# Two-part column accumulation on the Vector engine with a second progress semaphore, and a batched load of the chunk offsets

A Trainium2 kernel in raw Bass, reviewed for correctness before it was run.

## The reference

~~~python
import numpy as np
import jax
import jax.numpy as jnp
def _softmax(x, axis=-1):
    return jax.nn.softmax(x, axis=axis)
def _gelu(x):
    return jax.nn.gelu(x, approximate=True)
def _silu(x):
    return jax.nn.silu(x)
def _sigmoid(x):
    return jax.nn.sigmoid(x)
def _layernorm(x, axis=-1, eps=1e-05):
    m = jnp.mean(x, axis=axis, keepdims=True)
    v = jnp.var(x, axis=axis, keepdims=True)
    return (x - m) / jnp.sqrt(v + eps)
def _scatter_add(tgt, idx, src, axis=0):
    return tgt.at[idx].add(src)
def _segment_sum(src, seg, n):
    return jax.ops.segment_sum(src, seg, n)
kernel_name = 'mk_gnn_preln_d2_gnn_r8_f8fe67'
def setup_inputs(seed: int=0):
    np.random.seed(seed)
    _w = jnp.asarray
    def _rec_inputs():
        import jax
        import jax.numpy as jnp
        _gk = jax.random.key(seed)
        x = -0.0003713 + 1 * jax.random.normal(jax.random.fold_in(_gk, 1), (6250, 256), jnp.float32)
        src = jax.random.randint(jax.random.fold_in(_gk, 2), (100000,), 0, 6250, jnp.int32)
        dst = jax.random.randint(jax.random.fold_in(_gk, 3), (100000,), 0, 6250, jnp.int32)
        _o = jnp.argsort(dst, stable=True)
        src = src[_o]
        dst = dst[_o]
        edge_type_2 = jax.random.randint(jax.random.fold_in(_gk, 13), (100000,), 0, 2, jnp.int32)
        return (x, src, dst, edge_type_2)
    x, src, dst, edge_type_2 = _rec_inputs()
    def _L0_gnn_setup():
        import jax, jax.numpy as jnp
        import numpy as np
        N, E, D, L = (6250, 200000, 256, 3)
        EPS = 1e-05
        key = jax.random.key(seed)
        ks = jax.random.split(key, 10)
        x = jax.random.normal(ks[0], (N, D), dtype=jnp.float32)
        edge_index = jax.random.randint(ks[1], (2, E), 0, N, dtype=jnp.int32)
        mask_embed = jax.random.normal(ks[2], (D,), dtype=jnp.float32)
        s = 1.0 / np.sqrt(D)
        Wl = jax.random.normal(ks[3], (L, D, D), dtype=jnp.float32) * s
        Wr = jax.random.normal(ks[4], (L, D, D), dtype=jnp.float32) * s
        b = jax.random.normal(ks[5], (L, D), dtype=jnp.float32) * 0.01
        gamma = 1.0 + 0.1 * jax.random.normal(ks[6], (L, D), dtype=jnp.float32)
        beta = 0.1 * jax.random.normal(ks[7], (L, D), dtype=jnp.float32)
        rmean = 0.1 * jax.random.normal(ks[8], (L, D), dtype=jnp.float32)
        rvar = 0.5 + jax.random.uniform(ks[9], (L, D), dtype=jnp.float32)
        return {'x': x, 'edge_index': edge_index, 'mask_embed': mask_embed, 'Wl': Wl, 'Wr': Wr, 'b': b, 'gamma': gamma, 'beta': beta, 'rmean': rmean, 'rvar': rvar}
    _L0_gnn_all = _L0_gnn_setup()
    _L0_gnn_in = {k: v for k, v in _L0_gnn_all.items() if k in ('mask_embed', 'Wl', 'Wr', 'b', 'gamma', 'beta', 'rmean', 'rvar')}
    del _L0_gnn_all
    def _L1_gnn_setup():
        import jax, jax.numpy as jnp
        import numpy as np
        N_NODES = 1250
        N_EDGES = 40000
        D = 256
        D_OUT = 256
        NUM_REL = 2
        key = jax.random.key(seed)
        ks = jax.random.split(key, 16)
        s = 1.0 / np.sqrt(D)
        inp = {}
        inp['feat'] = jax.random.normal(ks[0], (N_NODES, D), dtype=jnp.float32)
        inp['src'] = jax.random.randint(ks[1], (N_EDGES,), 0, N_NODES, dtype=jnp.int32)
        inp['dst'] = jax.random.randint(ks[2], (N_EDGES,), 0, N_NODES, dtype=jnp.int32)
        inp['rel'] = jax.random.randint(ks[3], (N_EDGES,), 0, NUM_REL, dtype=jnp.int32)
        inp['W_rel'] = jax.random.normal(ks[4], (NUM_REL, D, D), dtype=jnp.float32) * s
        inp['b_rel'] = jax.random.normal(ks[5], (NUM_REL, D), dtype=jnp.float32) * s
        inp['W_ih'] = jax.random.normal(ks[6], (4 * D, D), dtype=jnp.float32) * s
        inp['b_ih'] = jax.random.normal(ks[7], (4 * D,), dtype=jnp.float32) * s
        inp['b_hh'] = jax.random.normal(ks[8], (4 * D,), dtype=jnp.float32) * s
        h = D // 2
        inp['W1'] = jax.random.normal(ks[9], (h, D), dtype=jnp.float32) * s
        inp['b1'] = jax.random.normal(ks[10], (h,), dtype=jnp.float32) * s
        inp['W2'] = jax.random.normal(ks[11], (h, h), dtype=jnp.float32) * (1.0 / np.sqrt(h))
        inp['b2'] = jax.random.normal(ks[12], (h,), dtype=jnp.float32) * (1.0 / np.sqrt(h))
        inp['W3'] = jax.random.normal(ks[13], (D_OUT, h), dtype=jnp.float32) * (1.0 / np.sqrt(h))
        inp['b3'] = jax.random.normal(ks[14], (D_OUT,), dtype=jnp.float32) * (1.0 / np.sqrt(h))
        return inp
    _L1_gnn_all = _L1_gnn_setup()
    _L1_gnn_in = {k: v for k, v in _L1_gnn_all.items() if k in ('W_rel', 'b_rel', 'W_ih', 'b_ih', 'b_hh', 'W1', 'b1', 'W2', 'b2', 'W3', 'b3')}
    del _L1_gnn_all
    return {'x': x, 'src': src, 'dst': dst, 'edge_type_2': edge_type_2, 'L0_gnn_mask_embed': _L0_gnn_in['mask_embed'], 'L0_gnn_Wl': _L0_gnn_in['Wl'], 'L0_gnn_Wr': _L0_gnn_in['Wr'], 'L0_gnn_b': _L0_gnn_in['b'], 'L0_gnn_gamma': _L0_gnn_in['gamma'], 'L0_gnn_beta': _L0_gnn_in['beta'], 'L0_gnn_rmean': _L0_gnn_in['rmean'], 'L0_gnn_rvar': _L0_gnn_in['rvar'], 'L1_gnn_W_rel': _L1_gnn_in['W_rel'], 'L1_gnn_b_rel': _L1_gnn_in['b_rel'], 'L1_gnn_W_ih': _L1_gnn_in['W_ih'], 'L1_gnn_b_ih': _L1_gnn_in['b_ih'], 'L1_gnn_b_hh': _L1_gnn_in['b_hh'], 'L1_gnn_W1': _L1_gnn_in['W1'], 'L1_gnn_b1': _L1_gnn_in['b1'], 'L1_gnn_W2': _L1_gnn_in['W2'], 'L1_gnn_b2': _L1_gnn_in['b2'], 'L1_gnn_W3': _L1_gnn_in['W3'], 'L1_gnn_b3': _L1_gnn_in['b3']}
def reference(x, src, dst, edge_type_2, L0_gnn_mask_embed, L0_gnn_Wl, L0_gnn_Wr, L0_gnn_b, L0_gnn_gamma, L0_gnn_beta, L0_gnn_rmean, L0_gnn_rvar, L1_gnn_W_rel, L1_gnn_b_rel, L1_gnn_W_ih, L1_gnn_b_ih, L1_gnn_b_hh, L1_gnn_W1, L1_gnn_b1, L1_gnn_W2, L1_gnn_b2, L1_gnn_W3, L1_gnn_b3):
    import jax
    import jax.numpy as jnp
    def _L0_gnn_ref(x, edge_index, mask_embed, Wl, Wr, b, gamma, beta, rmean, rvar):
        import jax, jax.numpy as jnp
        import numpy as np
        N, E, D, L = (6250, 200000, 256, 3)
        EPS = 1e-05
        src, dst = (edge_index[0], edge_index[1])
        h = x.at[0].set(mask_embed)
        deg = jax.ops.segment_sum(jnp.ones((src.shape[0],), h.dtype), dst, num_segments=N)
        deg = jnp.maximum(deg, 1.0)[:, None]
        for i in range(L):
            agg = jax.ops.segment_sum(h[src], dst, num_segments=N) / deg
            z = agg @ Wl[i] + b[i] + h @ Wr[i]
            z = (z - rmean[i]) * jax.lax.rsqrt(rvar[i] + EPS) * gamma[i] + beta[i]
            if i != L - 1:
                z = jax.nn.relu(z)
            z = z + h
            h = z
        return h
    def _L1_gnn_ref(feat, src, dst, rel, W_rel, b_rel, W_ih, b_ih, b_hh, W1, b1, W2, b2, W3, b3):
        import jax, jax.numpy as jnp
        import numpy as np
        N_NODES = 1250
        N_EDGES = 40000
        D = 256
        D_OUT = 256
        NUM_REL = 2
        n_nodes = feat.shape[0]
        S = feat[src]
        def edge_nn(x, W, b):
            h = jax.nn.relu(x @ W.T + b)
            return jax.nn.relu(h @ W.T + b)
        msgs = jnp.zeros_like(S)
        for r in range(W_rel.shape[0]):
            msgs = jnp.where((rel == r)[:, None], edge_nn(S, W_rel[r], b_rel[r]), msgs)
        agg = jax.ops.segment_sum(msgs, dst, num_segments=n_nodes)
        gates = agg @ W_ih.T + b_ih + b_hh
        i, f, g, o = jnp.split(gates, 4, axis=-1)
        c = jax.nn.sigmoid(i) * jnp.tanh(g)
        hn = jax.nn.sigmoid(o) * jnp.tanh(c)
        x = jax.nn.relu(hn @ W1.T + b1)
        x = jax.nn.relu(x @ W2.T + b2)
        return x @ W3.T + b3
    edge_index = jnp.stack([src, dst])
    h = jnp.maximum(_layernorm(x, axis=-1), 0.0)
    x = x + _L0_gnn_ref(h, edge_index, L0_gnn_mask_embed, L0_gnn_Wl, L0_gnn_Wr, L0_gnn_b, L0_gnn_gamma, L0_gnn_beta, L0_gnn_rmean, L0_gnn_rvar)
    h = jnp.maximum(_layernorm(x, axis=-1), 0.0)
    x = x + _L1_gnn_ref(h, src, dst, edge_type_2, L1_gnn_W_rel, L1_gnn_b_rel, L1_gnn_W_ih, L1_gnn_b_ih, L1_gnn_b_hh, L1_gnn_W1, L1_gnn_b1, L1_gnn_W2, L1_gnn_b2, L1_gnn_W3, L1_gnn_b3)
    return x
_drawn_inputs = setup_inputs
def setup_inputs(seed=0):
    import zlib
    import numpy as np
    out = dict(_drawn_inputs(seed))
    spreads = {}
    factors = {'L0_gnn_mask_embed': 6.633,
     'L0_gnn_b': 8.0,
     'L1_gnn_b_rel': 6.422,
     'L1_gnn_b_ih': 64.0,
     'L1_gnn_b_hh': 59.666,
     'L1_gnn_b1': 6.005,
     'L1_gnn_b2': 3.718}
    for name, (base, spread) in spreads.items():
        noise = np.random.default_rng([zlib.crc32(name.encode()), seed]).standard_normal(out[name].shape)
        drawn = base * np.exp(spread * noise) if base else spread * noise
        out[name] = jnp.asarray(drawn.astype(out[name].dtype))
    for name, factor in factors.items():
        out[name] = (out[name] * factor).astype(out[name].dtype)
    return out
~~~

## The kernel before

This version passed the check below.

Parts that the change does not touch are left out, as marked.

~~~python
from contextlib import ExitStack
import concourse.bass as bass
from concourse import mybir
F32 = mybir.dt.float32
I32 = mybir.dt.int32
ALU = mybir.AluOpType
ACT = mybir.ActivationFunctionType
N, E, D = 6250, 100000, 256
P = 128
KD = D // P
TN = 125
TILES = N // TN
EP, EC = 125, E // 125
GROUP = 16
HALF = GROUP // 2
CHUNKS = -(-(E // P + TILES) // GROUP) * GROUP
GROUPS = CHUNKS // GROUP
BLOCKS = -(-CHUNKS // P)
CP = BLOCKS * P
LEAD = GROUPS - TILES
W = D + 1
CROW = CP // 2
PS = 4
LAYERS = 3
EPS = 1e-5
SRC_BITS = 13
DST_SHIFT, REL_SHIFT = SRC_BITS, 2 * SRC_BITS
BIG = float(1 << 20)
XB = 5
assert TN * TILES == N and EP * EC == E and CHUNKS * P >= E + TILES * P and LEAD >= 1
HOOKS = {0: (3, 6), 2: (2, 4, 8, 10, 13), 3: (2, 4, 8, 10, 12)}
def gnn(nc, x, src, dst, rel, mask_embed, Wl, Wr, b, gamma, beta, rmean, rvar,
        WrelT, b_rel, WihT, b_ih, b_hh, W1T, b1, W2T, b2, W3T, b3, out):
    ctx = ExitStack()
    with ctx:
        ctx.enter_context(nc.allow_non_contiguous_dma(reason="bias columns and row ends: a few elements"))
        def sb(name, shape, dt=F32):
            return ctx.enter_context(nc.sbuf_tensor(name, shape, dt))
        def sem(name):
            return ctx.enter_context(nc.semaphore(name))
        rec_dram = nc.dram_tensor("rec_dram", (E + P,), I32, kind="Internal").ap()
        slot_dram = nc.dram_tensor("slot_dram", (CP * P,), I32, kind="Internal").ap()
        H = [nc.dram_tensor(f"h{i}_dram", (N, D), F32, kind="Internal").ap() for i in range(LAYERS)]
        X1 = nc.dram_tensor("x1_dram", (N, D), F32, kind="Internal").ap()
        MSG = nc.dram_tensor("msg_dram", (2 * N, D), F32, kind="Internal").ap()
# ... lines 46 to 71 left out
        dloc = sb("dloc", [P, CP])
        keep = sb("keep", [P, CP])
        toff = sb("toff", [1, CP], I32)
        flags = sb("flags", [1, 2], I32)
        acc = sb("acc", [P, TILES * W])
        rows = sb("rows", [P, GROUP, W])
        onehot = sb("onehot", [P, GROUP, TN])
        idx_st = sb("idx_st", [P, GROUP], I32)
        deg = sb("deg", [P, 2])
        aggn = sb("aggn", [P, D])
# ... lines 82 to 108 left out
        blk = sb("blk", [P, BLOCKS, P], I32)
        xs = sb("xs", [TN, 2, XB, D])
        lns = sb("lns", [TN, XB, 6])
        lnm = sb("lnm", [TN, 2, XB, 3])
        e_tmp = sb("e_tmp", [EP, EC])
        st_pos = sb("st_pos", [EP, 8], I32)
        st_rec = sb("st_rec", [EP, 8], I32)
        ncnt = sb("ncnt", [EP, TILES])
        diag = sb("diag", [TILES, TILES])
        slot0 = sb("slot0", [EP, TILES])
        belong = acc[0:TILES, 0:CP]
        first = acc[0:TILES, CP:2 * CP]
        u_rel = acc[:, 2 * CP:3 * CP].bitcast(I32)
        u_f = acc[:, 3 * CP:6 * CP].rearrange("p (k c) -> p k c", k=3)
        e_scan = u_f[0:EP, 0, 0:EC]
        pos_f = u_f[0:EP, 1, 0:EC]
        pos_i = u_f[0:EP, 2, 0:EC].bitcast(I32)
        hot_i = onehot[:, :, :].rearrange("p a b -> p (a b)").bitcast(I32)
        u_src = hot_i[:, 0:CP]
        u_dst = hot_i[:, CP:2 * CP]
        weights = []
        lay = "l (k p) n -> p l k n"
        weights.append((bn[:, 0, :], rvar.rearrange("l d -> (l d)").partition_broadcast(P)))
        weights.append((bn[:, 1, :], gamma.rearrange("l d -> (l d)").partition_broadcast(P)))
        for k, w in enumerate((b, rmean, beta)):
            weights.append((bnrow[0:1, k, :], w.rearrange("(a l) d -> a (l d)", a=1)))
        weights.append((wl[:, :, :, :], Wl.rearrange(lay, p=P)))
        weights.append((wr[:, :, :, :], Wr.rearrange(lay, p=P)))
        weights.append((wrel[:, :, :, :], WrelT.rearrange(lay, p=P)))
        weights.append((brelc[:, :, :], b_rel.rearrange("r (k p) -> p r k", p=P)))
        weights.append((brelr[:, :, :], b_rel.rearrange("(a r) d -> a r d", a=1)))
        weights.append((wih[:, :, :], WihT.rearrange("(k p) n -> p k n", p=P)))
        weights.append((bihc[:, 0, :], b_ih.rearrange("(c p) -> p c", p=P)))
        weights.append((bihc[:, 1, :], b_hh.rearrange("(c p) -> p c", p=P)))
        weights.append((w1[:, :, :], W1T.rearrange("(k p) n -> p k n", p=P)))
        weights.append((w2[:, :], W2T))
        weights.append((w3[:, :], W3T))
        weights.append((b12[:, 0:1], b1.rearrange("(p a) -> p a", a=1)))
        weights.append((b12[:, 1:2], b2.rearrange("(p a) -> p a", a=1)))
        weights.append((b3r[0:1, :], b3.rearrange("(a d) -> a d", a=1)))
        N_WTS = len(weights)
        N_CONST = 16
        def bank(name):
            return ctx.enter_context(nc.psum_tensor(name, [P, 512], F32))
        ps = [bank(f"ps{i}") for i in range(PS)]
        pA, pB, pC, pD = bank("pA"), bank("pB"), bank("pC"), bank("pD")
        s_const = sem("s_const")
        s_wts = sem("s_wts")
        s_edges = sem("s_edges")
        s_float = sem("s_float")
        s_rec = sem("s_rec")
        s_rec_out = sem("s_rec_out")
        s_dv = sem("s_dv")
        s_pe = sem("s_pe")
        s_blk = sem("s_blk")
        s_flags = sem("s_flags")
        s_fill = sem("s_fill")
        s_posr = sem("s_posr")
        s_stage = sem("s_stage")
        s_scat = sem("s_scat")
        s_scat_all = sem("s_scat_all")
        s_pos = sem("s_pos")
        s_run = sem("s_run")
        s_chunks = sem("s_chunks")
        s_scan = sem("s_scan")
        s_scan_pe = sem("s_scan_pe")
        s_unp = sem("s_unp")
        s_turn = sem("s_turn")
        s_x = [sem("s_x0"), sem("s_x1")]
        s_lnstat = sem("s_lnstat")
        s_lnsq = sem("s_lnsq")
        s_lnr = sem("s_lnr")
        s_lnh = sem("s_lnh")
        s_h0 = [sem("s_h00"), sem("s_h01")]
        s_mask = sem("s_mask")
        s_bn = sem("s_bn")
        s_bnsq = sem("s_bnsq")
        s_table = sem("s_table")
        s_held_v = sem("s_held_v")
        s_held_s = sem("s_held_s")
        s_held_g = sem("s_held_g")
        s_idx = sem("s_idx")
        s_rows = [sem(f"s_rows{u}") for u in range(GROUP)]
        s_hot = sem("s_hot")
        s_sum = sem("s_sum")
        s_acc = sem("s_acc")
        def dense_sems(n):
            names = ("loaded", "xloaded", "deg", "res", "scaled", "tr", "trc", "z", "new", "stored", "stored2",
                     "var", "sd", "rstd", "norm", "trh", "trhc", "y1", "y1c", "y2", "y2c",
                     "gates", "gatec", "cell", "cellt", "hid", "w1", "w1c", "w2", "w2c")
            return {k: sem(f"s_{n}_{k}") for k in names}
        S_IN = dense_sems("in")
        S_LATE = dense_sems("late")
        block = ctx.enter_context(nc.Block())
        BASE = {L: L * TILES for L in range(LAYERS + 1)}
        def sp_dense(sp, L, t, S):
            rw = bass.ds(t * TN, TN)
            n = BASE[L]
            if L < LAYERS:
                sp.dma_start(ht[0:TN, :], H[L][rw, :]).then_inc(S["loaded"], 16)
            else:
                sp.dma_start(xt[0:TN, :], X1[rw, :]).then_inc(S["loaded"], 16)
            if L == LAYERS - 1:
                sp.dma_start(xt[0:TN, :], x[rw, :]).then_inc(S["xloaded"], 16)
            if L < LAYERS - 1:
                sp.wait_ge(S["new"], t + (n + 1))
                sp.dma_start(H[L + 1][rw, :], hn[0:TN, :]).then_inc(S["stored"], 16)
                sp.wait_ge(S["stored"], t * 16 + 16 * (n + 1))
            elif L == LAYERS - 1:
                sp.wait_ge(S["new"], t + (n + 1))
                sp.dma_start(X1[rw, :], x1t[0:TN, :]).then_inc(S["stored"], 16)
                sp.wait_ge(S["y2c"], t + 1)
                sp.wait_ge(S["stored"], t * 16 + 16 * (n + 1))
                sp.dma_start(MSG.rearrange("(r n) d -> n r d", r=2)[rw, :, :], msg[0:TN, :, :])\
                    .then_inc(S["stored2"], 16)
                sp.wait_ge(S["stored2"], t * 16 + 16)
            else:
                sp.wait_ge(S["new"], t + (n + 1))
                sp.dma_start(out[rw, :], hn[0:TN, :]).then_inc(S["stored"], 16)
                sp.wait_ge(S["stored"], t * 16 + 16 * (n + 1))
        def dve_scale(v, L, t, S):
            n = BASE[L]
            a = acc[0:TN, bass.ds(t * W, D)]
            if L < LAYERS:
                v.tensor_scalar(deg[0:TN, 0:1], acc[0:TN, bass.ds(t * W + D, 1)], 1.0, None, ALU.max)\
                    .then_inc(S["deg"], 1)
                v.wait_ge(S["deg"], t * 2 + (2 * n + 1))
                v.reciprocal(deg[0:TN, 1:2], deg[0:TN, 0:1]).then_inc(S["deg"], 1)
                v.wait_ge(S["deg"], t * 2 + (2 * n + 2))
                v.tensor_scalar(aggn[0:TN, :], a, deg[0:TN, 1:2], None, ALU.mult)\
                    .then_inc(S["scaled"], 1)
            else:
                v.tensor_copy(aggn[0:TN, :], a).then_inc(S["scaled"], 1)
        def dve_new(v, L, t, S):
            n = BASE[L]
            v.wait_ge(S["z"], t + (n + 1))
            v.wait_ge(S["loaded"], t * 16 + 16 * (n + 1))
            if L < LAYERS - 1:
                v.scalar_tensor_tensor(hn[0:TN, :], pB[0:TN, 0:D], 0.0, ht[0:TN, :], ALU.max, ALU.add)\
                    .then_inc(S["new"], 1)
            elif L == LAYERS - 1:
                v.tensor_tensor(x1t[0:TN, :], pB[0:TN, 0:D], ht[0:TN, :], ALU.add)\
                    .then_inc(S["res"], 1)
                v.wait_ge(S["res"], t + 1)
                v.wait_ge(S["xloaded"], t * 16 + 16)
                v.tensor_tensor(x1t[0:TN, :], x1t[0:TN, :], xt[0:TN, :], ALU.add)\
                    .then_inc(S["new"], 1)
                v.wait_ge(S["new"], t + (n + 1))
                v.bn_stats(stat[0:TN, 0:6], x1t[0:TN, :]).then_inc(S["var"], 1)
                v.wait_ge(S["var"], t * 2 + 1)
                v.sem_inc(s_held_v, 1)
                v.bn_aggr(stat[0:TN, 6:8], stat[0:TN, 0:6]).then_inc(S["var"], 1)
            else:
                v.tensor_tensor(hn[0:TN, :], pB[0:TN, 0:D], xt[0:TN, :], ALU.add)\
                    .then_inc(S["new"], 1)
        def dve_norm(v, t, S):
            v.wait_ge(S["sd"], t + 1)
            v.reciprocal(stat[0:TN, 9:10], stat[0:TN, 8:9]).then_inc(S["rstd"], 1)
            v.wait_ge(S["rstd"], t + 1)
            v.tensor_scalar(hn[0:TN, :], x1t[0:TN, :], stat[0:TN, 6:7], stat[0:TN, 9:10],
                            ALU.subtract, ALU.mult).then_inc(S["norm"], 1)
        def dve_cell(v, t, S):
            v.wait_ge(S["gatec"], t + 1)
            v.tensor_tensor(cell[:, 0, :, :], gate[:, 0:2, :], gate[:, 2:4, :], ALU.mult)\
                .then_inc(S["cell"], 1)
            v.wait_ge(S["cellt"], t + 1)
            v.tensor_tensor(cell[:, 0, :, :], gate[:, 4:6, :], cell[:, 1, :, :], ALU.mult)\
                .then_inc(S["hid"], 1)
        def act_turned(a, L, t, S):
            a.wait_ge(S["tr"], t + (BASE[L] + 1))
            k = 4 if L < LAYERS else 2
# ... lines 280 to 381 left out
        def _(sp):
# ... lines 383 to 409 left out
            sp.wait_ge(s_flags, 1)
            unsorted = sp.value_load(flags[0:1, 0:1], min_val=0, max_val=1)
            late = sp.value_load(flags[0:1, 1:2], min_val=0, max_val=1)
            with sp.If(unsorted > 0):
                sv = slot_dram.rearrange("(j p c) -> j p c", p=P, c=P)
# ... lines 415 to 430 left out
        def _(g):
# ... lines 432 to 452 left out
            iota(tile_p[:, 1:2], [[0, 1]], 0, W)
            iota(tile_p[:, 2:3], [[0, 1]], GROUP * LEAD, GROUP)
            g.memset(rows[:, :, :], 1.0).then_inc(s_sum, GROUP)
            g.wait_ge(s_flags, 1)
            unsorted = g.value_load(flags[0:1, 0:1], min_val=0, max_val=1)
            late = g.value_load(flags[0:1, 1:2], min_val=0, max_val=1)
            with g.If(unsorted > 0):
                g.wait_ge(s_fill, 16 * BLOCKS)
                with g.Fori(0, EC // 8) as c:
                    g.wait_ge(s_stage, c * 2 + 2)
                    g.sem_inc(s_held_g, 1)
                    for k in range(8):
                        g.indirect_dma_start(
                            slot_dram.rearrange("(n a) -> n a", a=1),
                            bass.IndirectOffsetOnAxis(st_pos[:, k:k + 1], 0),
                            st_rec[:, k:k + 1], None).then_inc(s_scat, 16)
                    g.wait_ge(s_scat, c * 128 + 128)
                    g.nop().then_inc(s_posr, 1)
                g.nop().then_inc(s_scat_all, 1)
            with g.If(unsorted == 0):
                g.wait_ge(s_rec_out, 32)
                for j in range(BLOCKS):
                    g.indirect_dma_start(blk[:, j, :], None, rec_dram.rearrange("(n a) -> n a", a=1),
                                         bass.IndirectOffsetOnAxis(run_start[:, j:j + 1], 0))\
                        .then_inc(s_run, 16)
                g.wait_ge(s_run, 16 * BLOCKS)
                g.nop().then_inc(s_blk, 16)
            g.wait_ge(s_mask, 16)
            for L in range(LAYERS + 1):
                if L > 0:
# ... lines 483 to 485 left out
                    with g.If(late > 0):
                        g.wait_ge(S_LATE["stored"], 16 * BASE[L])
                        if L == LAYERS:
                            g.wait_ge(S_LATE["stored2"], 16 * TILES)
                table = H[L] if L < LAYERS else MSG
                with g.Fori(0, GROUPS) as i:
                    for u in range(GROUP):
                        if u % HALF == 0:
                            g.wait_ge(s_idx, i * 2 + (L * (2 * GROUPS + 1) + u // HALF + 1))
                            g.sem_inc(s_held_g, 1)
                        g.indirect_dma_start(rows[:, u, 0:D], None, table,
                                             bass.IndirectOffsetOnAxis(idx_st[:, u:u + 1], 0))\
                            .then_inc(s_rows[u], 16)
        @block.scalar
        def _(a):
# ... lines 501 to 516 left out
            a.wait_ge(s_flags, 1)
            unsorted = a.value_load(flags[0:1, 0:1], min_val=0, max_val=1)
            late = a.value_load(flags[0:1, 1:2], min_val=0, max_val=1)
            with a.If(unsorted > 0):
                a.wait_ge(s_pos, 1)
                with a.Fori(0, EC // 8) as c:
                    a.wait_ge(s_posr, c + 1)
                    a.copy(st_pos[:, :], pos_i[:, bass.ds(c * 8, 8)]).then_inc(s_stage, 1)
                    a.copy(st_rec[:, :], e_rec[:, bass.ds(c * 8, 8)]).then_inc(s_stage, 1)
            a.wait_ge(s_table, 1)
            for L in range(LAYERS + 1):
                idx = idx0 if L < LAYERS else idx1
                def stage(i, h, L=L, idx=idx):
                    a.wait_ge(s_sum, i * GROUP + (L * CHUNKS + (h + 1) * HALF))
                    a.copy(idx_st[:, h * HALF:(h + 1) * HALF],
                           idx[:, bass.ds(i * GROUP + h * HALF, HALF)]).then_inc(s_idx, 1)
                def early(t, S):
                    act_turned(a, L, t, S)
# ... lines 535 to 538 left out
                def late_part(t, S):
# ... lines 540 to 543 left out
                    if L == LAYERS:
                        act_mlp(a, t, S, 1)
                        act_mlp(a, t, S, 2)
                a.wait_ge(s_sum, L * CHUNKS + GROUP)
                if L > 0:
                    a.wait_ge(s_idx, L * (2 * GROUPS + 1))
# ... lines 550 to 563 left out
        def _(v):
# ... lines 565 to 573 left out
            step(v.memset(cntb[:, TILES:TILES + 1], float(EC)))
            step(v.memset(acc[:, :], 0.0))
            v.wait_ge(s_float, 1)
            step(v.scalar_tensor_tensor(e_tmp[:, 0:EC - 1], e_f[:, 0:EC - 1], 1.0, e_f[:, 1:EC],
                                        ALU.mult, ALU.is_gt, accum_out=bad[:, 0:1]))
            own()
            step(v.tensor_copy(bad[:, 2:3], e_f[:, EC - 1:EC]))
# ... lines 581 to 585 left out
            with v.Fori(0, (TILES - 1) // 7) as c:
                for k in range(7):
                    v.tensor_scalar(e_tmp[:, :], e_f[:, :], bound[0:EP, bass.ds(c * 7 + (k + 1), 1)], 0.0,
                                    ALU.is_lt, ALU.add, accum_out=cntb[:, bass.ds(c * 7 + (k + 1), 1)])\
                        .then_inc(s_dv, 1)
                    v.wait_ge(s_dv, c * 7 + (dv + k + 1))
            dv += TILES - 1
            v.nop().then_inc(s_float, 1)
            step(v.tensor_scalar(e_rec[:, :], e_dst[:, :], DST_SHIFT, None, ALU.logical_shift_left))
            step(v.tensor_scalar(e_rel[:, :], e_rel[:, :], REL_SHIFT, None, ALU.logical_shift_left))
# ... lines 596 to 603 left out
            own()
            step(v.tensor_scalar(tli[:, 0:1], tl[:, 2:3], float(P - 1), None, ALU.add))
            own()
            step(v.tensor_scalar(tli[:, 0:1], tli[:, 0:1], 7, None, ALU.arith_shift_right))
# ... lines 608 to 611 left out
            own()
            step(v.tensor_tensor(tl[:, 5:6], tl[:, 4:5], tl[:, 3:4], ALU.add))
            step(v.scalar_tensor_tensor(vals[:, 1:2], tl[:, 4:5], -float(P), tl[:, 0:1], ALU.mult, ALU.add))
            step(v.tensor_copy(vals[:, 0:1], tile_p[:, 0:1]))
            step(v.tensor_copy(vals[:, 2:3], tl[:, 1:2]))
            step(v.tensor_scalar(first[:, :], chunk_iota[:, :], tl[:, 4:5], None, ALU.is_equal))
            own()
            step(v.tensor_tensor(tl[:, 6:7], tl[:, 5:6], tile_p[:, 2:3], ALU.is_gt))
            step(v.tensor_tensor(tl[:, 7:8], tl[:, 5:6], tile_p[:, 3:4], ALU.add))
            own()
            step(v.tensor_scalar(belong[:, :], chunk_iota[:, :], tl[:, 7:8], None, ALU.is_lt))
            own()
            v.scalar_tensor_tensor(belong[:, :], chunk_iota[:, :], tl[:, 4:5], belong[:, :],
                                   ALU.is_ge, ALU.mult).then_inc(s_chunks, 1)
            v.wait_ge(s_pe, 3)
            step(v.tensor_copy(info[:, :, :], pA[:, 0:3 * BLOCKS].rearrange("p (j c) -> p j c", c=3)))
            step(v.tensor_scalar(flags[0:1, 1:2], pA[0:1, 32:33], 0.0, None, ALU.is_gt))
            step(v.tensor_copy(flagf[0:1, 0:2], pA[0:1, 34:36]))
            own()
            step(v.tensor_tensor(flagf[0:1, 2:3], flagf[0:1, 0:1], flagf[0:1, 1:2], ALU.add))
            step(v.tensor_tensor(info[:, :, 1], info[:, :, 1], chunk_start[:, :], ALU.add))
            own()
            v.tensor_scalar(flags[0:1, 0:1], flagf[0:1, 2:3], 0.0, None, ALU.is_gt).then_inc(s_dv, 1)
# ... lines 635 to 637 left out
            own()
            v.nop().then_inc(s_flags, 1)
            for h in range(2):
                step(v.tensor_copy(toff[0:1, h * CROW:(h + 1) * CROW], (pB, pC)[h][0:1, 0:CROW]))
                step(v.tensor_scalar(keep[:, h * CROW:(h + 1) * CROW], (ps[0], ps[1])[h][:, 0:CROW], -1.0, 1.0,
                                     ALU.mult, ALU.add))
            v.wait_ge(s_bnsq, 1)
            step(v.reciprocal(bn[:, 0, :], bn[:, 0, :]))
            own()
            step(v.tensor_tensor(bn[:, 1, :], bn[:, 1, :], bn[:, 0, :], ALU.mult))
            step(v.tensor_tensor(bnrow[0:1, 0, :], bnrow[0:1, 0, :], bnrow[0:1, 1, :], ALU.subtract))
            own()
            step(v.tensor_tensor(bnrow[0:1, 0, :], bnrow[0:1, 0, :], bn[0:1, 1, :], ALU.mult))
            own()
            step(v.tensor_tensor(bnrow[0:1, 0, :], bnrow[0:1, 0, :], bnrow[0:1, 2, :], ALU.add))
            for w in (wl, wr):
                for k in range(KD):
                    step(v.tensor_tensor(w[:, :, k, :], w[:, :, k, :],
                                         bn[:, 1, :].rearrange("p (l d) -> p l d", d=D), ALU.mult))
            step(v.tensor_tensor(bihc[:, 0, :], bihc[:, 0, :], bihc[:, 1, :], ALU.add))
            for q in range(TILES // XB):
                v.wait_ge(s_x[q % 2], 16 * (q // 2 + 1))
                for k in range(XB):
                    step(v.bn_stats(lns[:, k, :], xs[:, q % 2, k, :]))
                own()
                for k in range(XB):
                    i = v.bn_aggr(lnm[:, q % 2, k, 0:2], lns[:, k, :])
                i.then_inc(s_lnstat, 1)
                v.wait_ge(s_lnsq, q + 1)
                step(v.reciprocal(lnm[:, q % 2, :, 2:3], lnm[:, q % 2, :, 2:3]))
                own()
                v.scalar_tensor_tensor(lnm[:, q % 2, :, 0:1], lnm[:, q % 2, :, 0:1], -1.0,
                                       lnm[:, q % 2, :, 2:3], ALU.mult, ALU.mult).then_inc(s_lnr, 1)
            v.wait_ge(s_dv, dv)
            unsorted = v.value_load(flags[0:1, 0:1], min_val=0, max_val=1)
            late = v.value_load(flags[0:1, 1:2], min_val=0, max_val=1)
            v.wait_ge(s_lnh, TILES // XB)
            with v.If(unsorted > 0):
                v.memset(pos_f[:, :], 0.0).then_inc(s_scan, 1)
                v.tensor_tensor(ncnt[:, :], cntb[:, 1:TILES + 1], cntb[:, 0:TILES], ALU.subtract)\
                    .then_inc(s_scan, 1)
                v.tensor_scalar(diag[:, :], ident[0:TILES, 0:TILES], tl[:, 4:5], float(P), ALU.mult, ALU.mult)\
                    .then_inc(s_scan, 1)
                v.wait_ge(s_scan_pe, 1)
                v.tensor_scalar(slot0[:, :], pA[0:EP, 0:TILES], -1.0, None, ALU.add).then_inc(s_scan, 1)
                v.wait_ge(s_scan, 4)
                with v.Fori(0, TILES) as t:
                    v.tensor_scalar(e_tmp[:, :], e_f[:, :], bound[0:EP, bass.ds(t, 1)], None, ALU.is_ge)\
                        .then_inc(s_scan, 1)
                    v.wait_ge(s_scan, t * 5 + 5)
                    v.scalar_tensor_tensor(e_tmp[:, :], e_f[:, :], bound[0:EP, bass.ds(t + 1, 1)],
                                           e_tmp[:, :], ALU.is_lt, ALU.mult).then_inc(s_scan, 1)
                    v.wait_ge(s_scan, t * 5 + 6)
                    v.tensor_tensor_scan(e_scan[:, :], ones[0:EP, 0:1].to_broadcast([EP, EC]), e_tmp[:, :],
                                         slot0[:, bass.ds(t, 1)], ALU.mult, ALU.add).then_inc(s_scan, 1)
                    v.wait_ge(s_scan, t * 5 + 7)
                    v.tensor_tensor(e_scan[:, :], e_scan[:, :], e_tmp[:, :], ALU.mult).then_inc(s_scan, 1)
                    v.wait_ge(s_scan, t * 5 + 8)
                    v.tensor_tensor(pos_f[:, :], pos_f[:, :], e_scan[:, :], ALU.add).then_inc(s_scan, 1)
                    v.wait_ge(s_scan, t * 5 + 9)
                v.tensor_copy(pos_i[:, :], pos_f[:, :]).then_inc(s_pos, 1)
                v.nop().then_inc(s_posr, 1)
            v.wait_ge(s_blk, 16)
            bf = blk[:, :, :].rearrange("p j c -> p (j c)")
            step(v.tensor_scalar(u_src[:, :], bf, (1 << SRC_BITS) - 1, None, ALU.bitwise_and))
            step(v.tensor_scalar(u_dst[:, :], bf, DST_SHIFT, (1 << SRC_BITS) - 1,
                                 ALU.logical_shift_right, ALU.bitwise_and))
            step(v.tensor_scalar(u_rel[:, :], bf, REL_SHIFT, None, ALU.logical_shift_right))
            own()
            for j in range(BLOCKS):
                step(v.tensor_scalar(u_f[:, 2, j * P:(j + 1) * P], slot_iota[:, :], info[:, j, 2:3], BIG,
                                     ALU.is_ge, ALU.mult))
            step(v.scalar_tensor_tensor(u_f[:, 1, :], u_rel[:, :], float(N), u_src[:, :], ALU.mult, ALU.add))
            step(v.tensor_copy(u_f[:, 0, :], u_src[:, :]))
            own()
            for j in range(BLOCKS):
                c = slice(j * P, (j + 1) * P)
                step(v.scalar_tensor_tensor(u_f[:, 2, c], u_dst[:, c], info[:, j, 0:1], u_f[:, 2, c],
                                            ALU.subtract, ALU.add))
            own()
            v.nop().then_inc(s_unp, 1)
            n = 0
            for k, to in enumerate((idx0, idx1, dloc)):
                for h in range(2):
                    c = slice(512 * h, min(512 * (h + 1), CP))
                    v.wait_ge(s_turn, n + 1)
                    i = v.tensor_copy(to[:, c], (ps + [pA, pB])[n][:, 0:c.stop - c.start])
                    n += 1
                    i.then_inc(s_dv, 1)
                    dv += 1
            v.wait_ge(s_dv, dv)
            v.nop().then_inc(s_table, 1)
            v.nop().then_inc(s_acc, PS)
            for L in range(LAYERS + 1):
                def chunk_head(i, L=L):
                    offs = [v.value_load(toff[0:1, bass.ds(i * GROUP + u, 1)], min_val=0,
                                         max_val=(TILES - 1) * W) for u in range(GROUP)]
                    for h in range(2):
                        v.wait_ge(s_sum, i * GROUP + (L * CHUNKS + (h + 1) * HALF))
                        v.tensor_tensor(
                            onehot[:, h * HALF:(h + 1) * HALF, :],
                            node_iota[:, :].unsqueeze(1).to_broadcast([P, HALF, TN]),
                            dloc[:, bass.ds(i * GROUP + h * HALF, HALF)].unsqueeze(2)
                            .to_broadcast([P, HALF, TN]), ALU.is_equal).then_inc(s_hot, 1)
                    return offs
                def add(i, u, offs, L=L):
                    v.wait_ge(s_sum, i * GROUP + (L * CHUNKS + GROUP + u + 1))
                    v.wait_ge(s_acc, i * GROUP + (L * CHUNKS + PS + u))
                    a = acc[0:TN, bass.ds(offs[u], W)]
                    v.scalar_tensor_tensor(a, a, keep[0:TN, bass.ds(i * GROUP + u, 1)],
                                           ps[u % PS][0:TN, 0:W], ALU.mult, ALU.add).then_inc(s_acc, 1)
                def stages(t, S, L=L):
                    out_ = [lambda: dve_new(v, L, t, S)]
                    if L == LAYERS - 1:
                        out_.append(lambda: dve_norm(v, t, S))
                    if L == LAYERS:
                        out_.insert(0, lambda: dve_cell(v, t, S))
                    return out_
                at = {0: (8,), 2: (6, 7), 3: (7, 14)}[0 if L < LAYERS - 1 else L]
                with v.Fori(0, LEAD) as i:
                    offs = chunk_head(i)
                    for u in range(GROUP):
                        add(i, u, offs)
                with v.Fori(0, TILES) as t:
                    i = t + LEAD
                    v.wait_ge(s_acc, i * GROUP + (L * CHUNKS + PS))
                    dve_scale(v, L, t, S_IN)
                    offs = chunk_head(i)
                    todo = stages(t, S_IN)
                    for u in range(GROUP):
                        add(i, u, offs)
                        if u in at:
                            todo[at.index(u)]()
                with v.If(late > 0):
                    v.wait_ge(s_acc, (L + 1) * CHUNKS + PS)
                    with v.Fori(0, TILES) as t:
                        dve_scale(v, L, t, S_LATE)
                        for s in stages(t, S_LATE):
                            s()
        @block.tensor
        def _(pe):
            pe.wait_ge(s_float, 2)
            pe.matmul(pA[0:TILES, 0:1], cntb[:, 0:TILES], ones[0:EP, 0:1], start=True, stop=True)
            pe.matmul(pA[0:TILES, 1:2], cntb[:, 1:TILES + 1], ones[0:EP, 0:1], start=True, stop=True)\
                .then_inc(s_pe, 1)
            pe.wait_ge(s_chunks, 1)
            pe.matmul(pA[0:TILES, 4:5], tri[0:TILES, 0:TILES], tl[:, 3:4], start=True, stop=True)\
                .then_inc(s_pe, 1)
            pe.wait_ge(s_chunks, 2)
            for j in range(BLOCKS):
                pe.matmul(pA[:, 3 * j:3 * j + 3], belong[:, j * P:(j + 1) * P], vals[:, :],
                          start=True, stop=True)
            pe.matmul(pA[:, 32:33], ones[0:TILES, :], tl[:, 6:7], start=True, stop=True)
            pe.matmul(pA[:, 34:36], ones[0:EP, :], bad[:, 0:2], start=True, stop=True)
            for h in range(2):
                c = slice(h * CROW, (h + 1) * CROW)
                pe.matmul((pB, pC)[h][0:1, 0:CROW], tile_p[:, 1:2], belong[:, c], start=True, stop=True)
                i = pe.matmul(ps[h][:, 0:CROW], ones[0:TILES, :], first[:, c], start=True, stop=True)
            i.then_inc(s_pe, 1)
            pe.wait_ge(s_flags, 1)
            unsorted = pe.value_load(flags[0:1, 0:1], min_val=0, max_val=1)
            late = pe.value_load(flags[0:1, 1:2], min_val=0, max_val=1)
            with pe.If(unsorted > 0):
                pe.wait_ge(s_scan, 3)
                pe.matmul(pA[0:EP, 0:TILES], tri[0:EP, 0:EP], ncnt[:, :], start=True, stop=False)
                pe.matmul(pA[0:EP, 0:TILES], ones[0:TILES, 0:EP], diag[:, :], start=False, stop=True)\
                    .then_inc(s_scan_pe, 1)
            pe.wait_ge(s_wts, 16 * N_WTS)
            pe.wait_ge(s_unp, 1)
            n = 0
            for k in range(3):
                for h in range(2):
                    c0, c1 = 512 * h, min(512 * (h + 1), CP)
                    for c in range(c0, c1, P):
                        i = pe.transpose((ps + [pA, pB])[n][:, c - c0:c - c0 + P], u_f[:, k, c:c + P],
                                         ident[:, :])
                    i.then_inc(s_turn, 1)
                    n += 1
            pe.wait_ge(s_table, 1)
            for L in range(LAYERS + 1):
                def product(i, u, L=L):
                    if u % HALF == 0:
                        pe.wait_ge(s_hot, i * 2 + (L * 2 * GROUPS + u // HALF + 1))
                    pe.wait_ge(s_rows[u], i * 16 + 16 * (L * GROUPS + 1))
                    pe.wait_ge(s_acc, i * GROUP + (L * CHUNKS + u + 1))
                    pe.matmul(ps[u % PS][0:TN, 0:W], onehot[:, u, :], rows[:, u, :], start=True, stop=True)\
                        .then_inc(s_sum, 1)
                with pe.Fori(0, LEAD) as i:
                    for u in range(GROUP):
                        product(i, u)
                with pe.Fori(0, TILES) as t:
                    todo = pe_stages(pe, L, t, S_IN)
                    for u in range(GROUP):
                        product(t + LEAD, u)
                        if u in hooks(L):
                            todo[hooks(L).index(u)]()
                with pe.If(late > 0):
                    with pe.Fori(0, TILES) as t:
                        for s in pe_stages(pe, L, t, S_LATE):
                            s()
_NAMES = ["x", "src", "dst", "edge_type_2", "L0_gnn_mask_embed", "L0_gnn_Wl", "L0_gnn_Wr", "L0_gnn_b",
          "L0_gnn_gamma", "L0_gnn_beta", "L0_gnn_rmean", "L0_gnn_rvar", "L1_gnn_W_rel", "L1_gnn_b_rel",
          "L1_gnn_W_ih", "L1_gnn_b_ih", "L1_gnn_b_hh", "L1_gnn_W1", "L1_gnn_b1", "L1_gnn_W2", "L1_gnn_b2",
          "L1_gnn_W3", "L1_gnn_b3"]
_TURNED = ("L1_gnn_W_rel", "L1_gnn_W_ih", "L1_gnn_W1", "L1_gnn_W2", "L1_gnn_W3")
def kernel(**inputs):
    import numpy as _np
    import concourse.bacc as _bacc
    from concourse import mybir as _mybir
    from concourse.bass_utils import run_bass_kernel_spmd as _run
    nc = _bacc.Bacc("TRN2", target_bir_lowering=False, num_devices=1)
    arrays, args = {}, []
    for name in _NAMES:
        a = _np.asarray(inputs[name])
        if name in _TURNED:
            a = _np.swapaxes(a, -1, -2)
        a = _np.ascontiguousarray(a)
        arrays[f"in_{name}_dram"] = a
        args.append(nc.dram_tensor(f"in_{name}_dram", a.shape, _mybir.dt.from_np(a.dtype),
                                   kind="ExternalInput").ap())
    args.append(nc.dram_tensor("out_0_dram", (N, D), _mybir.dt.float32, kind="ExternalOutput").ap())
# ... lines 859 to 862 left out
~~~

## The change

Every chunk's partial product is folded into the SBUF accumulator by a Vector instruction that has to wait for the previous chunk's update. The update is now split into columns 0–127 and 128–256, each with its own progress semaphore. A half then waits only for the same half of the previous chunk, and the other half runs while the first one's result drains. The sixteen tile offsets of a group are also fetched by one multi-value load without runtime bounds checks, instead of sixteen separate loads.

~~~diff
--- before.py
+++ after.py
@@ -190,8 +190,9 @@
         s_idx = sem("s_idx")
         s_rows = [sem(f"s_rows{u}") for u in range(GROUP)]
         s_hot = sem("s_hot")
         s_sum = sem("s_sum")
+        s_acc0 = sem("s_acc0")
         s_acc = sem("s_acc")
         def dense_sems(n):
             names = ("loaded", "xloaded", "deg", "res", "scaled", "tr", "trc", "z", "new", "stored", "stored2",
                      "var", "sd", "rstd", "norm", "trh", "trhc", "y1", "y1c", "y2", "y2c",
@@ -726,13 +727,16 @@
                     i.then_inc(s_dv, 1)
                     dv += 1
             v.wait_ge(s_dv, dv)
             v.nop().then_inc(s_table, 1)
+            v.nop().then_inc(s_acc0, PS)
             v.nop().then_inc(s_acc, PS)
             for L in range(LAYERS + 1):
                 def chunk_head(i, L=L):
-                    offs = [v.value_load(toff[0:1, bass.ds(i * GROUP + u, 1)], min_val=0,
-                                         max_val=(TILES - 1) * W) for u in range(GROUP)]
+                    _, offs = nc.values_load_multi_w_load_instructions(
+                        toff[0:1, bass.ds(i * GROUP, GROUP)], engines=(mybir.EngineType.DVE,),
+                        min_val=0, max_val=(TILES - 1) * W,
+                        skip_runtime_bounds_check_because="the table is made of offsets of tiles")
                     for h in range(2):
                         v.wait_ge(s_sum, i * GROUP + (L * CHUNKS + (h + 1) * HALF))
                         v.tensor_tensor(
                             onehot[:, h * HALF:(h + 1) * HALF, :],
@@ -741,12 +745,14 @@
                             .to_broadcast([P, HALF, TN]), ALU.is_equal).then_inc(s_hot, 1)
                     return offs
                 def add(i, u, offs, L=L):
                     v.wait_ge(s_sum, i * GROUP + (L * CHUNKS + GROUP + u + 1))
-                    v.wait_ge(s_acc, i * GROUP + (L * CHUNKS + PS + u))
-                    a = acc[0:TN, bass.ds(offs[u], W)]
-                    v.scalar_tensor_tensor(a, a, keep[0:TN, bass.ds(i * GROUP + u, 1)],
-                                           ps[u % PS][0:TN, 0:W], ALU.mult, ALU.add).then_inc(s_acc, 1)
+                    for s_part, c0, c1 in ((s_acc0, 0, P), (s_acc, P, W)):
+                        v.wait_ge(s_part, i * GROUP + (L * CHUNKS + PS + u))
+                        a = acc[0:TN, bass.ds(offs[u] + c0, c1 - c0)]
+                        v.scalar_tensor_tensor(a, a, keep[0:TN, bass.ds(i * GROUP + u, 1)],
+                                               ps[u % PS][0:TN, c0:c1], ALU.mult, ALU.add)\
+                            .then_inc(s_part, 1)
                 def stages(t, S, L=L):
                     out_ = [lambda: dve_new(v, L, t, S)]
                     if L == LAYERS - 1:
                         out_.append(lambda: dve_norm(v, t, S))
@@ -759,8 +765,9 @@
                     for u in range(GROUP):
                         add(i, u, offs)
                 with v.Fori(0, TILES) as t:
                     i = t + LEAD
+                    v.wait_ge(s_acc0, i * GROUP + (L * CHUNKS + PS))
                     v.wait_ge(s_acc, i * GROUP + (L * CHUNKS + PS))
                     dve_scale(v, L, t, S_IN)
                     offs = chunk_head(i)
                     todo = stages(t, S_IN)
@@ -768,8 +775,9 @@
                         add(i, u, offs)
                         if u in at:
                             todo[at.index(u)]()
                 with v.If(late > 0):
+                    v.wait_ge(s_acc0, (L + 1) * CHUNKS + PS)
                     v.wait_ge(s_acc, (L + 1) * CHUNKS + PS)
                     with v.Fori(0, TILES) as t:
                         dve_scale(v, L, t, S_LATE)
                         for s in stages(t, S_LATE):
~~~

## The check

The check is the build for the chip, then a run in the instruction-level simulator with its race detector on. The run must end, and the outputs must be finite and agree with the reference within bounds. The ways it can end:

A. it passes
B. a data race: two accesses to the same memory (SBUF, PSUM or DRAM) that nothing orders, a PSUM bank conflict among them
C. a semaphore race: a wait that different increments can meet, or an increment or clear that is not ordered with a wait and can change what the wait sees
D. deadlock or hang: instructions wait on each other for ever, whether the build finds the cycle, the simulator stops, or the run times out
E. NaN or inf turns up in an output or on the way
F. wrong values: finite, but they differ from the reference by more than the check allows
G. a read of memory that was never written or still holds another tile's data, or an access out of bounds
H. the build refuses the kernel: no space, an operand or instruction that the hardware rules do not allow, or a check of the builder such as low-precision accumulation
I. the chip stops the program with an error

## The review, before the run

**Release of the PSUM banks (least trust among the orderings).** PE overwrites `ps[u % PS]` after `pe.wait_ge(s_acc, i * GROUP + (L * CHUNKS + u + 1))`. Now only the second half increments `s_acc`; the first half increments `s_acc0`, which PE never waits on.

Take chunk n. PE's write of chunk n+4 needs `s_acc` ≥ n+5. With the initial `PS` = 4, that is n+1 second halves, so chunk n's second half is done. Its first half was issued earlier on the same in-order engine, so its read is over too.

The older code that passed already relies on this. Five `v.bn_aggr(lnm[...])` are issued, and only the last carries `i.then_inc(s_lnstat, 1)` before another engine takes over. The PE side does the same with its groups of matmuls and transposes. No bank is handed back early.

**Accumulator read after write.** Within `add`, columns 0–127 are touched only by the `s_acc0` part and columns 128–256 only by the `s_acc` part. Each part waits for `i * GROUP + (L * CHUNKS + PS + u)`, which is 4 plus the number of earlier chunks. Every previous update of that half is therefore complete, even when two successive chunks land in one tile. The two halves of one chunk share no accumulator bytes.

**`dve_scale`.** It reads columns 0–255 and, in the layers before the last, the degree in column 256, so it needs both halves. Both waits are present before it: `v.wait_ge(s_acc0, i * GROUP + (L * CHUNKS + PS))` and its `s_acc` twin. The late branch waits for `(L + 1) * CHUNKS + PS` on both.

**Counts.** `CHUNKS` is ceil(831/16)·16 = 832 and `GROUPS` is 52. `LEAD` is 2, and the two loops run 2 + 50 = 52 groups of 16. Each half increments once per chunk, giving 832 per layer and 4 + 3328 = 3332 at the end on both semaphores. No wait exceeds the reachable value.

`s_acc0` is incremented and awaited only by the Vector engine, so no other increment can satisfy its waits early. PE's sequence on `s_acc` is unchanged, so no new cycle of waits appears.

**Start.** The `acc` storage served earlier as scratch for `belong`, `first` and `u_f`. The last PE reads are covered by the `s_turn` waits and the Vector writes by `v.wait_ge(s_dv, dv)`. Both `nop` increments follow these waits.

**Matmul to add.** `v.wait_ge(s_sum, ...)` stands before the pair of halves. PE writes the whole 257-column product in one instruction, so both halves see finished data.

**Shapes and bounds.** The halves are 128 and 129 columns wide. The largest end is 49·257 + 128 + 129 = 12850, exactly `TILES * W`. PSUM columns 0–256 lie inside one 512-column fp32 bank. Each instruction has one PSUM tensor input, which the Trainium skill's PSUM page allows. All operands start at partition 0.

**Numerics.** Every element gets the same multiply by `keep` and the same add in the same chunk order. Results are unchanged.

**Offset load.** `toff[0:1, bass.ds(i * GROUP, GROUP)]` ends at column 832 of 896, and `toff` is written long before. Sixteen live values per group is what the separate loads needed too. The static limits still bound the address.

The open point is the builder call itself: the order of its returned pair, the keyword for skipping checks, and a dynamic slice as its source. No shown line uses this call elsewhere. If something is refused, it is here. Skipping the runtime check is harmless, since the offsets are built from `tile_p[:, 1:2]` as multiples of W.

**Resources.** One more semaphore on roughly 116 declared ones stays below the 256 on the core, of which some are reserved. SBUF and PSUM allocations do not change.

The place that deserves the least trust overall is the multi-value load, followed by the first half's implicit release of the bank.

Chances: A 78%, B 7%, C 2%, D 2%, E 1%, F 2%, G 1%, H 6%, I 1%.

Forecast: A

## The result

The version passed the check.

## Which parts matter

Each of these was run through the same check:

- the change without its part at lines 730 to 730 (from `v.nop().then_inc(s_acc, PS)`) of the kernel before: deadlocked ("DeadlockException: Deadlock detected! / simulate(): machine quiescent with 12 timeline(s) still parked — deadlock: /   core 0 I-151: parked on SemWait { wait: SyncWait { sync_type: semaphore, id: 166, ant_name: Some("s_in_new"), wait_mode: sem_ge_reg, wait_value: None, wait_reg: Some("SP_tmp_148") }, receive_overhead_ns: 0 }")
- the change without its part at lines 745 to 748 (from `v.wait_ge(s_acc, i * GROUP + (L * CHUNKS + PS + u))`) of the kernel before: deadlocked ("DeadlockException: Deadlock detected! / simulate(): machine quiescent with 6 timeline(s) still parked — deadlock: /   core 0 I-151: parked on SemWait { wait: SyncWait { sync_type: semaphore, id: 166, ant_name: Some("s_in_new"), wait_mode: sem_ge_reg, wait_value: None, wait_reg: Some("SP_tmp_148") }, receive_overhead_ns: 0 }")

## Why

The split needs two complete ledgers, one per column half, plus one release count for PE. Runs pin the first half's ledger; the second half's ledger and the release count rest on the pass.

**The starting value of `s_acc0`.** The first `add` (layer 0, first `LEAD` trip, `u` = 0) waits for `i * GROUP + (L * CHUNKS + PS + u)`, which is 4, on `s_acc0`. The only increment inside the loops is the `.then_inc(s_part, 1)` of the instruction after that wait. `v.nop().then_inc(s_acc0, PS)` supplies the 4 beforehand.

Without that line the run deadlocked. By count, the Vector engine waits for 4 at a semaphore that holds 0. The increment sits later in its own stream, so nothing can raise it. The printed waiter is SP on `s_in_new`. That count comes from `dve_new`, in the later `TILES` loop, so SP is a victim. PE gets through chunks 0 to 3 on the four of `s_acc`, then stops where chunk 4 needs 5.

**The increments of `s_acc0`.** With the old `add` and everything else kept, the run also deadlocked. The `LEAD` loop finishes, because that `add` waits on `s_acc` only. In the first `TILES` trip, `i` is 2, so `v.wait_ge(s_acc0, i * GROUP + (L * CHUNKS + PS))` asks for 36 while `s_acc0` holds 4. Again SP's wait on `s_in_new` depends on a `dve_new` that comes later in code.

In the full version each half adds 32 in the `LEAD` loop, so both semaphores stand at 36. Over a layer each adds 52·16 = 832, the `CHUNKS` stride in every wait.

**Read after write in `acc`.** Two successive chunks may belong to one tile. Within `add`, columns 0–127 are read and written by the first part only, columns 128–256 by the second only. Each part waits for all earlier updates of its own half. The second half waiting on `s_acc0` instead would lose this order (not run).

**Bank release.** PE reuses `ps[u % PS]` after waiting on `s_acc` alone: chunk n+4 needs n+5, which means chunk n's second half is done. Its first half is issued earlier on the same engine. In layers 0 and 1, within a group, no wait that PE makes before that write is tied to the first half's own increment, so there this rests on in-order completion, and the race detector raised nothing. Exchanging the two entries of the tuple would let PE in while the later part still reads the bank (not run).

**`dve_scale`.** It reads columns 0–255 and, in the layers before the last, the degree in 256, so both halves must be finished, and both waits stand before it. If a completed second half implies a completed first half, the new `s_acc0` waits here and in the `late` branch add no order. No run leaves them out, so their need is not settled.

**Offsets.** Sixteen values come from `toff[0:1, bass.ds(i * GROUP, GROUP)]`, ending at column 832 of 896. The build accepted the call, and outputs within bounds mean the second returned item is the list of offsets. The largest slice ends at 49·257 + 257 = 12850, the width of `acc`.

**Numerics.** Each element keeps its multiply by `keep`, its addend and its order.

Not settled: whether the check's inputs entered the `late` branch, and whether the change is faster.

## On a chip

The pass leaves open whether the first half's read of the bank is always over when the second half's increment reaches PE. The Trainium skill's tensor engine page gives VectorE a strict FIFO queue but states no such completion guarantee, and its PSUM page says a collision between two engines on one bank and quadrant gives an error and wrong data. Any gain in time is shown by nothing here.

## The review in hindsight

The forecast was right. Two steps decided it. One was the count for the banks: "PE's write of chunk n+4 needs `s_acc` ≥ n+5", which ties PE to the second half and the first half to issue order. The other was the total of 832 per layer on each semaphore, with the starting 4.

The review was thin on the starting value. It noted that both `nop` increments follow the right waits and used the 4 in its total, but did not say that the first `add` would wait on itself for ever without it. The first run shows that this line is essential.

It also left an argument half used. It trusted in-order completion to free the bank through `s_acc`, then noted both waits before `dve_scale` without saying that, by the same argument, the `s_acc0` one may be redundant.

The multi-value load, named as least trusted, was a fair place to doubt: no printed line used the call elsewhere, so the printed code could not settle it.

## What to carry to other kernels

When one instruction is split in two with a semaphore each, write out the starting value, the increments per trip and every wait of the new semaphore. A missing starting value or missing increments stopped the whole kernel here, and the printed waiter was another engine further down the chain. Then find every other engine that waited on the old semaphore, and check that it now follows both parts. A wait on the part issued last alone rests on in-order completion for the other part, which the pass here does not establish for a chip.
